# A change to a kernel

A Trainium2 kernel in raw Bass. Each change is traced through the code before it is run; then its result is given, and at the end why.

## The inputs

From the reference program:

~~~python
kernel_name = 'mk_perceiver_d1_seqx_r4_590e2e'
~~~

The reference program's inputs, by name, type and shape:

~~~text
x: float32 [1, 256, 512]
ctx_1024: float32 [1, 4096, 256]
L0_xattn_Wq: float32 [512, 512]
L0_xattn_bq: float32 [512]
L0_xattn_Wk: float32 [256, 512]
L0_xattn_bk: float32 [512]
L0_xattn_Wv: float32 [256, 512]
L0_xattn_bv: float32 [512]
L0_xattn_Wkv_dca: float32 [256, 1024]
L0_xattn_bkv_dca: float32 [1024]
L0_xattn_qn_w: float32 [32]
L0_xattn_qn_b: float32 [32]
L0_xattn_kn_w: float32 [32]
L0_xattn_kn_b: float32 [32]
L0_xattn_kn_dca_w: float32 [32]
L0_xattn_kn_dca_b: float32 [32]
L0_xattn_Wo: float32 [512, 512]
L0_xattn_bo: float32 [512]
L0_attn_W_in: float32 [2320, 512]
L0_attn_conv_w: float32 [1280, 4]
L0_attn_conv_b: float32 [1280]
L0_attn_dt_bias: float32 [16]
L0_attn_A_log: float32 [16]
L0_attn_D: float32 [16]
L0_attn_norm_weight: float32 [1024]
L0_attn_W_out: float32 [512, 1024]
L0_ffn_gate_w: float32 [64, 512]
L0_ffn_mask_up_w: float32 [8, 512, 8]
L0_ffn_gate_proj_w: float32 [8, 352, 512]
L0_ffn_up_proj_w: float32 [8, 352, 512]
L0_ffn_down_proj_w: float32 [8, 512, 352]
L0_ffn_inv_map: int32 [8, 8]
~~~

## The kernel

This version passes the check below. Parts that the changes do not touch are left out, as marked.

~~~python
import concourse.bass as bass
from concourse import mybir
from contextlib import ExitStack
F32 = mybir.dt.float32
F32R = mybir.dt.float32r
I32 = mybir.dt.int32
ALU = mybir.AluOpType
ACT = mybir.ActivationFunctionType
AX = mybir.AxisListType
P = 128
LQ = 256
QT = LQ // P
DM = 512
MC = DM // P
LK = 4096
NDCA = 16
KDIM = 256
KC = KDIM // P
H = 16
HD = 32
G = 4
NG = H // G
NB = 8
TB = LK // P // NB
# ... lines 25 to 27 left out
SCALE = float(HD) ** -0.5
def two_part(t):
    return t.bitcast(F32)
class Pools:
# ... lines 32 to 38 left out
    def sb(self, name, shape, dt=F32):
        return self.ctx.enter_context(self.nc.sbuf_tensor(name, shape, dt))
    def ps(self, name, shape):
        return self.ctx.enter_context(self.nc.psum_tensor(name, shape, F32))
    def sem(self, name):
        self.sems.append(self.nc.alloc_semaphore(name))
        return self.sems[-1]
    def chain(self, eng, name):
        sem, count = self.sem(name), [0]
        def link(ins):
            count[0] += 1
            ins.then_inc(sem, 1)
            eng.wait_ge(sem, count[0])
        return link
def bc(ap, axis, n):
    ap = ap.unsqueeze(axis)
# ... lines 55 to 64 stand in the diff
        aggr = p.sb("x_aggr", [P, QT, 2])
        xr = p.sb("x_rstd", [P, QT])
        mhalf = p.sb("minus_half", [P, 32])
        cin = p.sb("ctx_in", [P, NB, TB, KDIM])
        wkv = p.sb("w_kv", [P, KC, 2 * DM])
        wsp = p.sb("w_kv_parts", [P, 2, KC, 2 * DM], F32R)
# ... lines 71 to 77 stand in the diff
        qb = p.sb("qn_b", [P, HD])
        dw = p.sb("kn_dca_w", [NDCA, HD])
        db = p.sb("kn_dca_b", [NDCA, HD])
        mean = p.sb("w_mean", [P, MC * H])
        q = p.sb("q", [P, QT * H, HD])
        qsq = p.sb("q_sq", [P, QT * H, HD])
        qv = p.sb("q_var", [P, QT * H])
        qs = p.sb("q_stack", [P, QT, H, 3 * HD], F32R)
        spare = cin[:].rearrange("p b t c -> p (b t c)")
        qall = spare[0:3 * HD, 0:H * LQ].rearrange("p (h l) -> p h l", h=H).bitcast(F32R)
# ... lines 88 to 93 stand in the diff
        kdv = p.sb("k_dca_var", [NDCA, H])
        kdb = p.sb("k_dca_blocks", [P, NG, G * NDCA])
        sd = p.sb("s_dca", [P, QT * H, NDCA])
        sm = p.sb("s_dca_max", [P, QT * H])
        ssum = p.sb("s_dca_sum", [P, QT * H])
        mkd = p.sb("mask_k_dca", [P, G, NDCA])
        mvd = p.sb("mask_v_dca", [G * NDCA, G, HD])
        rep = p.sb("repeat_dca", [NDCA, G, NDCA])
# ... lines 102 to 116 stand in the diff
        block = ctx.enter_context(nc.Block())
# ... lines 118 to 143 stand in the diff
            act.dma_start(qb[:], io["L0_xattn_qn_b"].partition_broadcast(P)).then_inc(par_in, 16)
            act.dma_start(dw[:], io["L0_xattn_kn_dca_w"].partition_broadcast(NDCA)).then_inc(par_in, 16)
            act.dma_start(db[:], io["L0_xattn_kn_dca_b"].partition_broadcast(NDCA)).then_inc(par_in, 16)
            for h in range(G):
# ... lines 148 to 163 stand in the diff
                               ACT.Copy).then_inc(qst_ready, 1)
            for i in range(2):
                act.wait_ge(qT_ps, i + 1)
                act.activation(qT[:, 2 * i:2 * i + 2, :], psb[i][:].rearrange("p (c l) -> p c l", c=2), ACT.Copy).then_inc(qT_ready, 1)
# ... lines 168 to 170 left out
        def _(pool):
            link = p.chain(pool, "pool_chain")
            link(pool.memset(keep.ident[:], 0.0))
            link(pool.affine_select(out=keep.ident[:], in_=keep.ident[:], compare_op=ALU.not_equal, fill=1.0, base=0,
                                    pattern=[[-1, P]], channel_multiplier=1))
            pool.memset(mhalf[:], -0.5).then_inc(mask_done, 1)
            pool.wait_ge(mask_done, 1)
            pool.wait_ge(var_ready, 1)
            pool.tensor_tensor(xr[:], xr[:], mhalf[:, 0:QT], ALU.pow).then_inc(rstd_ready, 1)
# ... lines 180 to 196 left out
            pool.memset(keep.eps[:], 0.0).then_inc(mask_done, 1)
            pool.wait_ge(var_ready, 2)
            pool.tensor_tensor(qv[:], qv[:], mhalf[:, 0:QT * H], ALU.pow).then_inc(rstd_ready, 1)
            pool.wait_ge(var_ready, 3)
            pool.tensor_tensor(kdv[:], kdv[:], mhalf[0:NDCA, 0:H], ALU.pow).then_inc(rstd_ready, 1)
# ... lines 202 to 212 stand in the diff
                link(dve.bn_aggr(aggr[:, t, :], stat[:, t, :]))
            dve.tensor_scalar(xr[:], aggr[:, :, 1], 1e-5, None, ALU.add).then_inc(var_ready, 1)
            def low(b):
# ... lines 216 to 277 stand in the diff
            dve.wait_ge(mask_done, 2)
            dve.wait_ge(kdT_ps, 1)
            for g in range(NG):
                dve.tensor_tensor(kdb[:, g, :].rearrange("p (h k) -> p h k", h=G),
                                  bc(psa[0][:, g * NDCA:(g + 1) * NDCA], 1, G), mkd[:], ALU.mult).then_inc(blocks_ready, 1)
            dve.wait_ge(vrep_ps, 1)
            for g in range(NG):
                dve.tensor_tensor(vdb[:, g, :], psa[1][0:G * NDCA, g * P:(g + 1) * P],
                                  mvd[:].rearrange("p h d -> p (h d)"), ALU.mult).then_inc(blocks_ready, 1)
            dve.wait_ge(sd_ps, 1)
            s3 = psa[0][:].rearrange("p (h k) -> p h k", k=NDCA)
            link(dve.tensor_reduce(sm[:], s3, AX.X, ALU.max))
            dve.tensor_tensor(sd[:], s3, bc(sm[:], 2, NDCA), ALU.subtract).then_inc(sdm_ready, 1)
            dve.wait_ge(sde_ready, 1)
            link(dve.tensor_reduce(ssum[:], sd[:], AX.X, ALU.add))
            link(dve.reciprocal(ssum[:], ssum[:]))
            dve.tensor_tensor(sd[:], sd[:], bc(ssum[:], 2, NDCA), ALU.mult).then_inc(pd_ready, 1)
            for i in range(2):
                dve.wait_ge(pdT_ps, i + 1)
                dve.tensor_copy(pdT[:, 2 * i:2 * i + 2, :], psb[i][0:G * NDCA, :].rearrange("p (c l) -> p c l", c=2)).then_inc(pdT_ready, 1)
            for i in range(2):
                dve.wait_ge(cd_ps, i + 1)
                dve.tensor_copy(dcaT[:, 2 * i:2 * i + 2, :], psa[i][:].rearrange("p (c l) -> p c l", c=2)).then_inc(keep.dca_done, 1)
# ... lines 301 to 307 stand in the diff
                for t in range(TB):
# ... lines 309 to 314 stand in the diff
                    last = pe.transpose(psa[c // 2][:, (c % 2) * LQ + t * P:(c % 2) * LQ + (t + 1) * P],
# ... lines 316 to 331 stand in the diff
                    pe.wait_ge(qst_ready, b - 1)
                for hh in range(2):
                    for t in range(QT):
                        last = pe.transpose(psa[b % 2][0:3 * HD, hh * LQ + t * P:hh * LQ + (t + 1) * P],
                                            two_part(qs[:, t, 2 * b + hh, :]), keep.ident[:])
                last.then_inc(qst_ps, 1)
            pe.wait_ge(kdc_ready, 1)
            for g in range(NG):
                for t in range(QT):
                    src = q[:, t * H + g * G:t * H + (g + 1) * G, :].rearrange("p h d -> p (h d)")
                    last = pe.transpose(psb[g // 2][:, (g % 2) * LQ + t * P:(g % 2) * LQ + (t + 1) * P], src, keep.ident[:])
                if g % 2:
                    last.then_inc(qT_ps, 1)
            pe.wait_ge(kd_ready, 1)
            pe.wait_ge(mask_done, 2)
            pe.wait_ge(qst_ready, NB)
# ... lines 348 to 350 left out
            pe.matmul(psa[1][0:G * NDCA, :], rep[:].rearrange("p h k -> p (h k)"), kd[:, DM:], start=True, stop=True).then_inc(vrep_ps, 1)
            pe.wait_ge(blocks_ready, 2 * NG)
            pe.wait_ge(qT_ready, 2)
            for t in range(QT):
                for g in range(NG):
                    at = (t * NG + g) * G * NDCA
# ... lines 357 to 359 left out
            for g in range(NG):
                for t in range(QT):
                    src = sd[:, t * H + g * G:t * H + (g + 1) * G, :].rearrange("p h k -> p (h k)")
                    last = pe.transpose(psb[g // 2][0:G * NDCA, (g % 2) * LQ + t * P:(g % 2) * LQ + (t + 1) * P], src, keep.ident[:])
# ... lines 364 to 366 left out
            for g in range(NG):
                last = pe.matmul(psa[g // 2][:, (g % 2) * LQ:(g % 2 + 1) * LQ], vdb[:, g, :], pdT[:, g, :], start=True, stop=True)
                if g % 2:
                    last.then_inc(cd_ps, 1)
# ... lines 371 to 384 stand in the diff
        kv = p.sb("k_var", [P, NB, TB * G])
        kn = keep.x1[:, 0, :].rearrange("p (t n) -> p t n", t=TB)
        ktf = keep.x1[:, 1, :]
        PR = 4
        pr = p.sb("probs", [P, PR, 2, LQ])
        prs = p.sb("probs_pair_sum", [P, 2, 2 * LQ])
        mx = p.sb("row_max", [P, QT, NB])
# ... lines 392 to 395 left out
        mhalf = p.sb("minus_half2", [P, TB * G])
        epst = p.sb("k_eps", [P, TB * G])
        ones = p.sb("ones_hd", [P, HD])
        ps_e = [p.ps(f"ps_e{i}", [P, 2 * LQ]) for i in range(2)]
        ps_m = [p.ps(f"ps_m{i}", [P, BK]) for i in range(2)]
        ps_o = [p.ps(f"ps_o{i}", [P, 2 * LQ]) for i in range(2)]
        ps_kv = p.ps("ps_kv", [P, BK])
# ... lines 403 to 421 stand in the diff
        def keys_in(b):
            return min(BK, KEYS - b * BK)
        def tile_keys(t):
            return min(P, KEYS - t * P)
# ... lines 426 to 428 left out
        at = lambda k, lag: (k - lag) // 2 if k is not None and k >= lag and (k - lag) % 2 == 0 and (k - lag) // 2 < NB else None
        SQ, RED, POW, NORM, TURN, HIGH, LOW = 2,3,4,8,9,10,11
        TURNS = 2 * NB + LOW
# ... lines 432 to 435 left out
        def stack_high(sp, h, c):
            ks = slice(c * 2 * BK, (c + 1) * 2 * BK)
            hr = slice(h * HD, (h + 1) * HD)
            for row in (0, 2 * HD):
                sp.dma_start(two_part(kst[h % 2][row:row + HD, ks]), two_part(kth[hr, ks])).then_inc(kst_in[h % 2][c], 16)
        def stack_low(sp, h, c):
            ks = slice(c * 2 * BK, (c + 1) * 2 * BK)
            hr = slice(h * HD, (h + 1) * HD)
            sp.dma_start(two_part(kst[h % 2][HD:2 * HD, ks]), two_part(ktl[hr, ks])).then_inc(kst_in[h % 2][c], 16)
        def stack(sp, h, c):
            stack_high(sp, h, c)
            stack_low(sp, h, c)
# ... lines 448 to 472 stand in the diff
                        stack_high(sp, 0, c)
# ... lines 474 to 489 stand in the diff
                stack(sp, 1, c)
                sp.wait_ge(s["v_evac"], 4 * (c + 1))
                copy_v(c)
            group(0, True)
            with sp.Fori(1, NG - 1) as g:
                group(g, True)
# ... lines 496 to 503 stand in the diff
                pool.wait_ge(s["kss_ready"], gp * NB + b + 1)
                pool.tensor_tensor(kv[:, b, :], kv[:, b, :], epst[:], ALU.add).then_inc(s["kvar_ready"], 1)
                pool.wait_ge(s["kvar_ready"], gp * NB + b + 1)
                pool.tensor_tensor(kv[:, b, :], kv[:, b, :], mhalf[:], ALU.pow).then_inc(s["krstd_ready"], 1)
            def group(g, more):
                for h in range(G):
                    n = g * G + h
                    for u in range(UN):
                        k = turn_in(h, u)
                        if more and at(k, POW) is not None:
                            rstd(g + 1, at(k, POW))
                        if u % 2 and u < UN - 1:
                            pair = u // 2
                            pool.wait_ge(s["p_ready"], n * UN + u + 1)
                            wait(pool, "sum_ready", n * 4 + pair // 2)
                            pool.tensor_tensor(prs[:, pair % 2, :], pr[:, (u - 1) % PR].rearrange("p t l -> p (t l)"),
# ... lines 520 to 525 stand in the diff
            group(NG - 1, False)
        @block.scalar
        def _(act):
            def values(gp, hv, first):
                act.wait_ge(s["kv_evac"], gp * HV + hv + 1)
# ... lines 531 to 533 left out
                act.activation(vnew[:, 2 * hv:2 * hv + 2, :].rearrange("p t (h d) -> p t h d", d=HD), src[:, :, :, HD:], ACT.Copy).then_inc(s["v_evac"], 1)
            def square(gp, b):
                act.wait_ge(s["kv_evac"], gp * HV + 2 * b + 2)
                wait(act, "kss_ready", gp * NB + b)
                act.activation(ksq[:], kc[:, b % KR], ACT.Square, scale=HD ** -0.5).then_inc(s["ksq_ready"], 1)
            def high(gp, b, first):
                bank = KTB[first][b % len(KTB[first])]
                act.wait_ge(s["kt_ps"], gp * NB + b + 1)
                wait(act, "ktlo_ready", gp * NB + b)
                if not first and b % 2 == 0:
                    act.wait_ge(kst_in[1][b // 2], gp * 96)
                act.activation(ktf, bank[:], ACT.Identity, bias=keep.knb[:], scale=keep.knw[:]).then_inc(s["ktf_ready"], 1)
                act.activation(kth[:, b * BK:(b + 1) * BK], bank[:], ACT.Identity, bias=keep.knb[:], scale=keep.knw[:]).then_inc(s["kthi_ready"], 1)
            def out_parts(n, h):
# ... lines 548 to 550 left out
                act.activation(o[:], ps_o[h % 2][:], ACT.Copy).then_inc(s["o_ready"], 1)
            def head_out(g, n, h):
# ... lines 553 to 555 left out
                rows = slice(h * HD, (h + 1) * HD)
                act.activation(og[rows].rearrange("p t l -> p (t l)"), ps_o[h % 2][rows, :], ACT.Copy).then_inc(s["og_ready"], 1)
            def group(g, more):
                for h in range(G):
                    n = g * G + h
                    before = isinstance(n, int) and n == 0
                    for u in range(UN):
# ... lines 563 to 577 left out
                        if more and k is not None and k < HV:
                            values(g + 1, k, False)
                        if more and at(k, SQ) is not None:
                            square(g + 1, at(k, SQ))
# ... lines 582 to 588 stand in the diff
                if at(k, SQ) is not None:
                    square(0, at(k, SQ))
                if at(k, HIGH) is not None:
                    high(0, at(k, HIGH), True)
            group(0, True)
            with act.Fori(1, NG - 1) as g:
                group(g, True)
            group(NG - 1, False)
            out_parts(NG * G - 1, G - 1)
            head_out(NG - 1, NG * G - 1, G - 1)
        @block.vector
        def _(dve):
            def evacuate(gp, hv, first):
                dve.wait_ge(s["kv_ps"], gp * HV + hv + 1)
                src = KVB[first][hv % len(KVB[first])][:].rearrange("p (t h e) -> p t h e", t=2, e=2 * HD)
                bias = bc(bg[:].rearrange("p (h e) -> p h e", e=2 * HD), 1, 2)
                if hv % 2 == 0 and not (first and hv // 2 < KR):
                    dve.wait_ge(s["kn_ready"], gp * NB + hv // 2 - KR + 1)
                half = slice(hv % 2 * 2 * G, (hv % 2 + 1) * 2 * G)
                dve.tensor_tensor(kc[:, hv // 2 % KR, half, :].rearrange("p (t h) d -> p t h d", t=2), src[:, :, :, 0:HD],
                                  bias[:, :, :, 0:HD], ALU.add).then_inc(s["kv_evac"], 1)
            def reduce(gp, b):
                dve.wait_ge(s["ksq_ready"], gp * NB + b + 1)
                dve.tensor_reduce(kv[:, b, :], ksq[:], AX.X, ALU.add).then_inc(s["kss_ready"], 1)
            def norm(gp, b):
                dve.wait_ge(s["krstd_ready"], gp * NB + b + 1)
                wait(dve, "kt_ps", gp * NB + b)
                dve.tensor_tensor(kn.rearrange("p t (h d) -> p (t h) d", d=HD), kc[:, b % KR], bc(kv[:, b, :], 2, HD), ALU.mult).then_inc(s["kn_ready"], 1)
            def low(gp, b, first):
                dve.wait_ge(s["kthi_ready"], gp * NB + b + 1)
                if not first and b % 2 == 0:
                    dve.wait_ge(kst_in[1][b // 2], gp * 96)
                ks = slice(b * BK, (b + 1) * BK)
                dve.tensor_tensor(ktl[:, ks], ktf, two_part(kth[:, ks]), ALU.subtract).then_inc(s["ktlo_ready"], 1)
# ... lines 623 to 635 left out
            def minus_max(n):
# ... lines 637 to 641 left out
                dve.tensor_tensor(mp[:, :, 1], nm[:], two_part(mp[:, :, 0]), ALU.subtract).then_inc(s["mp_ready"], 1)
            def max_rows(n, h):
                dve.wait_ge(s["mt_ps"], n + 1)
                dve.tensor_copy(qg[3 * HD:, h, :], ps_m[0][0:2, 0:LQ]).then_inc(s["qm_ready"], 1)
            def normalise(g):
# ... lines 647 to 653 left out
                dve.tensor_tensor(keep.ctxT[:, bass.ts(g, LQ)], og[:, 0, :], og[:, 1, :], ALU.mult).then_inc(s["cx_ready"], 1)
                yield
            def group(g, more):
                for h in range(G):
                    n = g * G + h
                    for u in range(UN):
# ... lines 660 to 670 left out
                            for m in max_units(u, 1):
                                row_max(n + 1, m)
                        if h == 0 and u == 7:
# ... lines 674 to 680 stand in the diff
            for u in range(MXU):
                row_max(0, u)
            minus_max(0)
            max_rows(0, 0)
            group(0, True)
            with dve.Fori(1, NG - 1) as g:
                group(g, True)
            group(NG - 1, False)
            for _ in normalise(NG - 1):
                pass
        @block.tensor
        def _(pe):
            def project(gp, hv, first):
                if hv == 0:
                    pe.wait_ge(s["wg_in"], gp * 32 + 32)
                bank = KVB[first][hv % len(KVB[first])]
                wait(pe, "v_evac", gp * HV + hv + 1 - len(KVB[first]))
# ... lines 698 to 702 left out
                last.then_inc(s["kv_ps"], 1)
            def turn(gp, b, first):
                bank = KTB[first][b % len(KTB[first])]
                pe.wait_ge(s["kn_ready"], gp * NB + b + 1)
                wait(pe, "kthi_ready", gp * NB + b + 1 - len(KTB[first]))
                for t in range(TB):
                    last = pe.transpose(bank[:, t * P:(t + 1) * P], kn[:, t, :], keep.ident[:])
                last.then_inc(s["kt_ps"], 1)
            def max_unit(g, h, n, u):
                kb, t = divmod(u, QT)
                m = keys_in(kb)
                if u == 0:
                    pe.wait_ge(q_in[h], g * 16 + 16)
# ... lines 716 to 754 left out
            def fold(n, h):
                pe.wait_ge(s["o_ready"], n + 1)
                rows = slice(h * HD, (h + 1) * HD)
                pe.matmul(ps_o[h % 2][rows, :], keep.fold[:], o[:], start=True, stop=True).then_inc(s["f_ready"], 1)
# ... lines 759 to 786 left out
                        for m in max_units(u, 1) if ahead else ():
                            unit_of(m)
            def finish(g, n, h):
# ... lines 790 to 796 stand in the diff
                if at(k, TURN) is not None:
                    turn(0, at(k, TURN), True)
            for u in range(MXU):
# ... lines 800 to 805 stand in the diff
            group(NG - 1, False)
            finish(NG - 1, NG * G - 1, G - 1)
            fold(NG * G - 1, G - 1)
def project_attention(nc, io, keep, d_scr):
    with ExitStack() as ctx:
# ... lines 811 to 814 left out
        c = p.sb("ctx_sum", [P, NG * LQ])
        dca = p.sb("dca_again", [P, NG * LQ])
        ps = [p.ps(f"ps_wo{t}", [P, DM]) for t in range(QT)]
        dca_in = p.sem("dca_in")
        wo_in, xb_in, xb_ready, c_ready, wo_ps = (p.sem(n) for n in ("wo_in", "xb_in", "xb_ready", "c_ready", "wo_ps"))
        block = ctx.enter_context(nc.Block())
        @block.sync
        def _(sp):
            sp.dma_start(dca[:], d_scr).then_inc(dca_in, 16)
            sp.dma_start(wo[:], io["L0_xattn_Wo"].rearrange("(c p) n -> p c n", p=P)).then_inc(wo_in, 16)
            sp.dma_start(bo[:], io["L0_xattn_bo"].partition_broadcast(P)).then_inc(xb_in, 16)
            sp.dma_start(x[:], io["x"].rearrange("o (t p) d -> p (o t) d", p=P)).then_inc(xb_in, 16)
        @block.vector
        def _(dve):
            dve.wait_ge(dca_in, 16)
            dve.tensor_tensor(c[:], keep.ctxT[:], dca[:], ALU.add).then_inc(c_ready, 1)
            dve.wait_ge(xb_in, 32)
            dve.tensor_tensor(x[:], x[:], bc(bo[:], 1, QT), ALU.add).then_inc(xb_ready, 1)
            dve.wait_ge(xb_ready, 1)
            for t in range(QT):
                dve.wait_ge(wo_ps, t + 1)
                dve.tensor_tensor(keep.x1[:, t, :], ps[t][:], x[:, t, :], ALU.add).then_inc(keep.x1_ready, 1)
# ... lines 837 to 849 left out
CT = DI // P
XT = (DI + 2 * NS) // P
# ... lines 852 to 862 left out
def load_expert(sp, io, keep, g, j):
    full = (FT - 1) * P
    for n, w, t in (("g", io["L0_ffn_gate_proj_w"], keep.wg[j]), ("u", io["L0_ffn_up_proj_w"], keep.wu[j])):
        sp.dma_start(t[:, 0:FT - 1, :], w[bass.ds(g, 1), 0:full, :].rearrange("o (i p) d -> p (o i) d", p=P)).then_inc(keep.w_in[n, j], 16)
        sp.dma_start(t[0:FI - full, FT - 1, :], w[bass.ds(g, 1), full:, :].rearrange("o p d -> p (o d)")).then_inc(keep.w_in[n, j], 16)
    sp.dma_start(keep.wd[j][:], io["L0_ffn_down_proj_w"][bass.ds(g, 1), :, :].rearrange("o (c p) i -> p (o c) i", p=P)).then_inc(keep.w_in["d", j], 16)
def mixer_projections(nc, io, keep):
    with ExitStack() as ctx:
        p = Pools(nc, ctx)
        stat = p.sb("u_stat", [P, QT, 6])
        aggr = p.sb("u_aggr", [P, QT, 2])
        ur = p.sb("u_rstd", [P, QT])
        un = p.sb("u", [P, QT, DM])
        mhalf = p.sb("minus_half3", [P, QT])
# ... lines 877 to 899 left out
        s = {n: p.sem("m_" + n) for n in names.split()}
        w_in = [p.sem(f"w_rows_in{i}") for i in range(2)]
# ... lines 902 to 905 left out
        def _(sp):
            sp.dma_start(wdt[:], wv[(CT + XT) * P:, :]).then_inc(s["wd_in"], 16)
            rows = wv[0:(CT + XT) * P, :].rearrange("(i j p) d -> i j p d", j=2, p=P)
            for j in range(2):
                sp.dma_start(w[:, j, :], rows[NZ, j]).then_inc(w_in[j], 16)
            sp.dma_start(cw[:], io["L0_attn_conv_w"].rearrange("(c p) k -> p c k", p=P)).then_inc(s["conv_in"], 16)
            sp.dma_start(cb[:], io["L0_attn_conv_b"].rearrange("(c p) -> p c", p=P), allow_slow_non_contiguous=True).then_inc(s["conv_in"], 16)
            sp.dma_start(dtb[:], io["L0_attn_dt_bias"].partition_broadcast(P)).then_inc(keep.mix_par_in, 16)
# ... lines 914 to 918 left out
            def load_w(i, row):
                for j in range(2):
                    sp.wait_ge(s["wT_ps"], 2 * i + j - 1)
                    sp.dma_start(w[:, j, :], rows[row, j]).then_inc(w_in[j], 16)
# ... lines 923 to 980 left out
        def _(dve):
# ... lines 982 to 1000 left out
            def conv(i):
                for k in range(TAPS):
                    for j in range(2):
# ... lines 1004 to 1006 left out
                        if k == 0:
# ... lines 1008 to 1010 left out
                            ins = dve.tensor_scalar(cv[:, j, 0, :], src, taps[:, 0:1], cb[:, bass.ts(m, 1)], ALU.mult, ALU.add)
                        else:
                            dve.wait_ge(s["conv_ready"], (i * TAPS + k - 1) * 2 + j + 1)
                            ins = dve.scalar_tensor_tensor(cv[:, j, k, :], src, taps[:, k:k + 1], cv[:, j, k - 1, :], ALU.mult, ALU.add)
# ... lines 1015 to 1091 left out
def mixer(nc, io, keep):
    with ExitStack() as ctx:
# ... lines 1094 to 1107 left out
        mhalf = p.sb("minus_half4", [P, QT])
# ... lines 1109 to 1272 left out
def route(nc, io, keep):
    with ExitStack() as ctx:
        p = Pools(nc, ctx)
        stat = p.sb("h_stat", [P, QT, 6])
        aggr = p.sb("h_aggr", [P, QT, 2])
        hr = p.sb("h_rstd", [P, QT])
        hn = p.sb("h_norm", [P, QT, DM])
        mhalf = p.sb("minus_half5", [P, QT])
# ... lines 1281 to 1291 left out
        sm = p.sb("router_sum", [P, QT])
# ... lines 1293 to 1451 left out
INNER = [min(P, FI - i * P) for i in range(FT)]
# ... lines 1453 to 1491 left out
def experts(nc, io, keep):
    with ExitStack() as ctx:
# ... lines 1494 to 1509 left out
        rows = INNER
# ... lines 1511 to 1535 left out
        def _(dve):
# ... lines 1537 to 1543 left out
            def turn(g, j, more):
# ... lines 1545 to 1547 left out
                for i in range(FT):
                    r = rows[i]
                    dve.wait_ge(s["sg_ready"], g * FT + i + 1)
                    dve.tensor_tensor(ac[0:r, i, :], sg[0:r, i, :], ps_gu[(j * FT + i) % 2][0:r, LQ:], ALU.mult).then_inc(s["ac_ready"], 1)
# ... lines 1552 to 1554 left out
                    dve.tensor_tensor(al[0:r, i, :], ac[0:r, i, :], two_part(ah[0:r, i, :]), ALU.subtract).then_inc(s["al_ready"], 1)
# ... lines 1556 to 1561 left out
                for t in range(QT):
                    dve.wait_ge(s["y_ps"], g * QT + t + 1)
                    weight = keep.scal[:, bass.ds(g + t * FG, 1)]
                    dve.scalar_tensor_tensor(keep.x1[:, t, :], ps_y[t][:], weight, keep.x1[:, t, :], ALU.mult, ALU.add).then_inc(s["y_read"], 1)
# ... lines 1566 to 1623 left out
def declare_experts(f, keep):
    two = lambda name, shape: [f.sb(f"{name}{i}", shape, F32R) for i in range(2)]
    keep.gh, keep.gl = two("gate_T_hi", [P, MC, FI]), two("gate_T_lo", [P, MC, FI])
    keep.uh, keep.ul = two("up_T_hi", [P, MC, FI]), two("up_T_lo", [P, MC, FI])
    keep.dh, keep.dl = two("down_T_hi", [P, FT, DM]), two("down_T_lo", [P, FT, DM])
    keep.ps_t = [f.ps(f"ps_wt_{i}", [P, DM]) for i in range(2)]
    keep.wt_ps, keep.wt_hi, keep.wt_lo = f.sem("f_wt_ps"), f.sem("f_wt_hi"), f.sem("f_wt_lo")
    keep.hT = f.sb("h_T", [P, MC, LQ])
    keep.muT = f.sb("mask_up_T", [P, DM])
    keep.softz = f.sb("group_softmax_rows", [P, FG * LQ])
    keep.scal = f.sb("group_weight", [P, QT * FG])
    keep.muT_ready, keep.scal_ready, keep.softz_ready = f.sem("muT_ready"), f.sem("scal_ready"), f.sem("softz_ready")
def build_program(nc, io, out):
    with ExitStack() as ctx:
        p = Pools(nc, ctx)
        keep = Keep()
        keep.ident = p.sb("ident", [P, P])
        keep.x1 = p.sb("x1", [P, QT, DM])
        keep.x1_ready, keep.kn_in, keep.dca_done = p.sem("x1_ready"), p.sem("kn_in"), p.sem("dca_done")
        keep.x2_ready = p.sem("x2_ready")
        q_scr = nc.dram_tensor("q_scratch", [3 * HD, H, LQ], F32).ap()
        w_scr = nc.dram_tensor("w_scratch", [P, 2, KC, 2 * DM], F32).ap()
        b_scr = nc.dram_tensor("b_scratch", [P, 2 * DM], F32).ap()
        d_scr = nc.dram_tensor("dca_scratch", [P, NG * LQ], F32).ap()
        with ExitStack() as actx:
# ... lines 1649 to 1652 left out
            keep.knb = a.sb("kn_b", [P, 1])
            keep.ctxT = a.sb("attn_T", [P, NG * LQ])
            with ExitStack() as cctx:
# ... lines 1656 to 1661 stand in the diff
        with ExitStack() as fctx:
            f = Pools(nc, fctx)
            two = lambda name, shape: [f.sb(f"{name}{i}", shape) for i in range(2)]
            keep.wg, keep.wu, keep.wd = two("gate_rows_", [P, FT, DM]), two("up_rows_", [P, FT, DM]), two("down_rows_", [P, MC, FI])
            keep.w_in = {(n, j): f.sem(f"{n}_in{j}") for n in "gud" for j in range(2)}
            with ExitStack() as mctx:
# ... lines 1668 to 1674 left out
                keep.ones = m.sb("ones", [P, P])
# ... lines 1676 to 1678 left out
                keep.mix_par_in, keep.wo_in, keep.dAU_ready = m.sem("mix_par_in"), m.sem("w_out_in"), m.sem("dAU_ready")
# ... lines 1680 to 1684 left out
        with ExitStack() as ectx:
            done = Pools(nc, ectx).sem("done")
            block = ectx.enter_context(nc.Block())
            @block.sync
            def _(sp):
                sp.dma_start(out.rearrange("o (t p) d -> p (o t) d", p=P), keep.x1[:]).then_inc(done, 16)
                sp.wait_ge(done, 16)
# ... lines 1692 to 1701 left out
    io = {n: nc.dram_tensor(n, a.shape, mybir.dt.from_np(a.dtype), kind="ExternalInput").ap() for n, a in arrays.items()}
# ... lines 1703 to 1706 left out
~~~

## The check

Each version is built for the chip and then run in the instruction-level simulator with its race detector on. The run must end, and the outputs must be finite and agree with the reference within bounds. A version can fail by a data race, a semaphore race, a deadlock, NaN or inf, wrong values, a read of memory that it has not written, or a refusal by the build. The simulator fills memory that was never written with NaN and refuses most reads of bytes that still belong to an earlier tile. The race detector takes semaphore waits and drains, with what follows from them, as order. Queue order serves between TensorE's matmuls and transposes, except in the row-tile case below; on another engine it does not order a compute instruction's write after an earlier compute instruction's read, whatever the distance. It also counts as data races, when nothing orders them, two engines on one PSUM bank and 32-partition quadrant, reads included; two matmuls from different row tiles of one tiling mode into one bank and quadrant; and two Pool instructions in which different Q7 cores both read or both write the same 16 partitions, the cores being counted from each operand's start partition. A wait on an engine's compute instruction covers its earlier compute instructions. Most reads of SBUF or PSUM bytes last written under another tensor's name are refused, padding included.

## Change 1, to the kernel above

~~~diff
--- before.py
+++ after.py
@@ -55,10 +55,16 @@
     shape = list(ap.shape)
     shape[axis] = n
     return ap.to_broadcast(shape)
+def load_group_weights(sp, keep, w_scr, b_scr, g):
+    sp.dma_start(two_part(keep.wg[:]), w_scr[:, :, :, bass.ts(g, 2 * P)]).then_inc(keep.wg_in, 16)
+    sp.dma_start(keep.bg[:], b_scr[:, bass.ts(g, 2 * P)]).then_inc(keep.wg_in, 16)
+def load_head_queries(sp, keep, q_scr, g, h):
+    sp.dma_start(two_part(keep.qg[0:3 * HD, h, :]), q_scr[:, bass.ds(g * G + h, 1), :].rearrange("p h l -> p (h l)")).then_inc(keep.q_in[h], 16)
 def prepare_attention(nc, io, keep, q_scr, w_scr, b_scr, d_scr):
     with ExitStack() as ctx:
         p = Pools(nc, ctx)
-        x = p.sb("x_in", [P, QT, DM])
+        x = keep.x1
+        dcaT = keep.ctxT[:].rearrange("p (g l) -> p g l", g=NG)
         xn = p.sb("x_norm", [P, QT, DM])
         xT = p.sb("x_norm_T", [P, MC, LQ])
         stat = p.sb("x_stat", [P, QT, 6])
@@ -71,7 +77,6 @@
         wq = p.sb("w_q", [P, MC, DM])
         bq = p.sb("b_q", [P, DM])
         bkv = p.sb("b_kv", [P, 2 * DM])
-        dcaT = p.sb("dca_T", [P, NG, LQ])
         wd = p.sb("w_dca", [P, KC, 2 * DM])
         bd = p.sb("b_dca", [NDCA, 2 * DM])
         qw = p.sb("qn_w", [P, HD])
@@ -88,6 +93,7 @@
         pdT = spare[0:G * NDCA, H * LQ:(H + 4) * LQ].rearrange("p (g l) -> p g l", g=NG)
         qT = spare[:, (H + 4) * LQ:(H + 8) * LQ].rearrange("p (g l) -> p g l", g=NG)
         vdb = spare[0:G * NDCA, (H + 8) * LQ:(H + 10) * LQ].rearrange("p (g n) -> p g n", g=NG)
+        yd = p.sb("y_dca", [NDCA, KDIM])
         ydT = p.sb("y_dca_T", [P, KC, NDCA])
         kd = p.sb("kv_dca", [NDCA, 2 * DM])
         kdsq = p.sb("k_dca_sq", [NDCA, H, HD])
@@ -102,15 +108,15 @@
         psc = [p.ps(f"ps_ctx{i}", [P, KC, BK]) for i in range(2)]
         psa = [p.ps(f"ps_a{i}", [P, DM]) for i in range(2)]
         psb = [p.ps(f"ps_b{i}", [P, DM]) for i in range(2)]
-        x_in, mask_done, pool_aux = p.sem("x_in_"), p.sem("masks_done"), p.sem("pool_aux")
+        x_in, yd_in, mask_done = p.sem("x_in_"), p.sem("yd_in"), p.sem("masks_done")
         ctx_in = [p.sem(f"ctx_in{b}") for b in range(NB)]
         wkv_in, wq_in, wd_in, par_in = p.sem("wkv_in"), p.sem("wq_in"), p.sem("wd_in"), p.sem("par_in")
         cT_ready, chi_ready, clo_ready = p.sem("cT_ready"), p.sem("chi_ready"), p.sem("clo_ready")
         var_ready, rstd_ready = p.sem("var_ready"), p.sem("rstd_ready")
-        xn_ready, xT_ps, xT_ready = p.sem("xn_ready"), p.sem("xT_ps"), p.sem("xT_ready")
-        wq_ready, q_ps, qc_ready, qsq_ready = p.sem("wq_ready"), p.sem("q_ps"), p.sem("qc_ready"), p.sem("qsq_ready")
-        q_ready, qst_ps, qst_ready, qT_ps, qT_ready = (p.sem(n) for n in ("q_ready", "qst_ps", "qst_ready", "qT_ps", "qT_ready"))
-        wsp_ready, scr_out = p.sem("wsp_ready"), p.sem("scr_out")
+        xn_ready, qh_ready, xT_ps, xT_ready = p.sem("xn_ready"), p.sem("qh_ready"), p.sem("xT_ps"), p.sem("xT_ready")
+        wq_ready, wkc_ready, wsh_ready, wd_ready, ydT_ps, q_ps, qc_ready, qsq_ready = p.sem("wq_ready"), p.sem("wkc_ready"), p.sem("wsh_ready"), p.sem("wd_ready"), p.sem("ydT_ps"), p.sem("q_ps"), p.sem("qc_ready"), p.sem("qsq_ready")
+        qn_ready, q_ready, qst_ps, qst_ready, qT_ps, qT_ready = (p.sem(n) for n in ("qn_ready", "q_ready", "qst_ps", "qst_ready", "qT_ps", "qT_ready"))
+        wsp_ready, scr_out, q_out, d_out = p.sem("wsp_ready"), p.sem("scr_out"), p.sem("q_out"), p.sem("d_out")
         yd_ready, kd_ps, kdc_ready, kdsq_ready, kd_ready = (p.sem(n) for n in ("yd_ready", "kd_ps", "kdc_ready", "kdsq_ready", "kd_ready"))
         kdT_ps, vrep_ps, blocks_ready, sd_ps, sdm_ready, sde_ready = (p.sem(n) for n in ("kdT_ps", "vrep_ps", "blocks_ready", "sd_ps", "sdm_ready", "sde_ready"))
         pd_ready, pdT_ps, pdT_ready, cd_ps = (p.sem(n) for n in ("pd_ready", "pdT_ps", "pdT_ready", "cd_ps"))
@@ -118,26 +124,32 @@
         @block.sync
         def _(sp):
             sp.dma_start(x[:], io["x"].rearrange("o (t p) d -> p (o t) d", p=P)).then_inc(x_in, 16)
+            sp.dma_start(wq[:], io["L0_xattn_Wq"].rearrange("(c p) n -> p c n", p=P)).then_inc(wq_in, 16)
+            sp.dma_start(bq[:], io["L0_xattn_bq"].partition_broadcast(P)).then_inc(wq_in, 16)
             for b in range(NB):
                 src = io["ctx_1024"][0, b * BK:(b + 1) * BK, :].rearrange("(t p) c -> p t c", p=P)
                 sp.dma_start(cin[:, b], src).then_inc(ctx_in[b], 16)
             sp.wait_ge(wsp_ready, 1)
             sp.dma_start(w_scr, two_part(wsp[:])).then_inc(scr_out, 16)
+            sp.dma_start(b_scr, bkv[:]).then_inc(scr_out, 16)
+            sp.wait_ge(scr_out, 32)
+            load_group_weights(sp, keep, w_scr, b_scr, 0)
             sp.wait_ge(qst_ready, NB)
-            sp.dma_start(q_scr, two_part(qall)).then_inc(scr_out, 16)
-            sp.dma_start(b_scr, bkv[:]).then_inc(scr_out, 16)
+            sp.dma_start(q_scr, two_part(qall)).then_inc(q_out, 16)
+            sp.wait_ge(q_out, 16)
+            for h in range(G):
+                load_head_queries(sp, keep, q_scr, 0, h)
             sp.wait_ge(keep.dca_done, 2)
-            sp.dma_start(d_scr, dcaT[:].rearrange("p g l -> p (g l)")).then_inc(scr_out, 16)
-            sp.wait_ge(scr_out, 64)
+            sp.dma_start(d_scr, keep.ctxT[:]).then_inc(d_out, 16)
+            sp.wait_ge(d_out, 16)
         @block.scalar
         def _(act):
             w3 = lambda a: a.rearrange("(c p) n -> p c n", p=P)
+            act.dma_start(yd[:], io["ctx_1024"][0, LK - NDCA:, :]).then_inc(yd_in, 16)
             act.dma_start(wkv[:, :, 0:DM], w3(io["L0_xattn_Wk"])).then_inc(wkv_in, 16)
             act.dma_start(wkv[:, :, DM:], w3(io["L0_xattn_Wv"])).then_inc(wkv_in, 16)
             act.dma_start(bkv[:, 0:DM], io["L0_xattn_bk"].partition_broadcast(P)).then_inc(wkv_in, 16)
             act.dma_start(bkv[:, DM:], io["L0_xattn_bv"].partition_broadcast(P)).then_inc(wkv_in, 16)
-            act.dma_start(wq[:], w3(io["L0_xattn_Wq"])).then_inc(wq_in, 16)
-            act.dma_start(bq[:], io["L0_xattn_bq"].partition_broadcast(P)).then_inc(wq_in, 16)
             act.dma_start(wd[:], w3(io["L0_xattn_Wkv_dca"])).then_inc(wd_in, 16)
             act.dma_start(bd[:], io["L0_xattn_bkv_dca"].partition_broadcast(NDCA)).then_inc(wd_in, 16)
             act.dma_start(qw[:], io["L0_xattn_qn_w"].partition_broadcast(P)).then_inc(par_in, 16)
@@ -148,16 +160,31 @@
                 rows = slice(h * HD, (h + 1) * HD)
                 act.dma_start(keep.knw[rows, :], io["L0_xattn_kn_w"].unsqueeze(1)).then_inc(keep.kn_in, 16)
                 act.dma_start(keep.knb[rows, :], io["L0_xattn_kn_b"].unsqueeze(1)).then_inc(keep.kn_in, 16)
-            for b in range(NB):
+            def high(b):
                 act.wait_ge(cT_ready, b + 1)
                 act.activation(keep.cTh[:, :, b * BK:(b + 1) * BK], psc[b % 2][:], ACT.Copy).then_inc(chi_ready, 1)
+            act.wait_ge(ydT_ps, 1)
+            act.activation(ydT[:], psb[0][:, 0:KC * NDCA].rearrange("p (c k) -> p c k", c=KC), ACT.Copy).then_inc(yd_ready, 1)
+            high(0)
+            high(1)
             for i in range(2):
                 act.wait_ge(xT_ps, i + 1)
                 act.activation(xT[:, 2 * i:2 * i + 2, :], psa[i][:].rearrange("p (c l) -> p c l", c=2), ACT.Copy).then_inc(xT_ready, 1)
+            high(2)
+            act.wait_ge(wkc_ready, 1)
+            act.activation(wsp[:, 0], wkv[:], ACT.Copy).then_inc(wsh_ready, 1)
+            high(3)
             act.wait_ge(qc_ready, 1)
             act.activation(qsq[:], q[:], ACT.Square).then_inc(qsq_ready, 1)
+            high(4)
+            high(5)
             act.wait_ge(kdc_ready, 1)
             act.activation(kdsq[:], kd[:, 0:DM].rearrange("p (h d) -> p h d", d=HD), ACT.Square).then_inc(kdsq_ready, 1)
+            high(6)
+            high(7)
+            act.wait_ge(qn_ready, 1)
+            for i in range(2):
+                act.activation(qs[:].rearrange("p t h e -> p (t h) e")[:, :, i * HD:(i + 1) * HD], q[:], ACT.Copy).then_inc(qh_ready, 1)
             for b in range(NB):
                 act.wait_ge(qst_ps, b + 1)
                 act.activation(qall[:, 2 * b:2 * b + 2, :], psa[b % 2][0:3 * HD, :].rearrange("p (h l) -> p h l", h=2),
@@ -202,11 +229,16 @@
         @block.vector
         def _(dve):
             link = p.chain(dve, "dve_chain")
-            def centre(w, groups):
+            def centre(w, groups, done=None):
                 n = w.shape[0]
                 link(dve.tensor_reduce(mean[0:n, 0:groups], w, AX.X, ALU.add))
                 link(dve.tensor_scalar(mean[0:n, 0:groups], mean[0:n, 0:groups], 1.0 / HD, None, ALU.mult))
-                link(dve.tensor_tensor(w, w, bc(mean[0:n, 0:groups], 2, HD), ALU.subtract))
+                ins = dve.tensor_tensor(w, w, bc(mean[0:n, 0:groups], 2, HD), ALU.subtract)
+                if done is None:
+                    link(ins)
+                else:
+                    ins.then_inc(done, 1)
+                    dve.wait_ge(done, 1)
             dve.wait_ge(x_in, 16)
             for t in range(QT):
                 link(dve.bn_stats(stat[:, t, :], x[:, t, :]))
@@ -216,62 +248,59 @@
                 dve.wait_ge(chi_ready, b + 1)
                 part = slice(b * BK, (b + 1) * BK)
                 dve.tensor_tensor(keep.cTl[:, :, part], psc[b % 2][:], two_part(keep.cTh[:, :, part]), ALU.subtract).then_inc(clo_ready, 1)
+            heads = lambda w: w.rearrange("p (h d) -> p h d", d=HD)
+            dve.wait_ge(rstd_ready, 1)
+            for t in range(QT):
+                dve.tensor_scalar(xn[:, t, :], x[:, t, :], aggr[:, t, 0:1], xr[:, t:t + 1], ALU.subtract, ALU.mult).then_inc(xn_ready, 1)
+            dve.wait_ge(wq_in, 32)
+            centre(wq[:].rearrange("p c (h d) -> p (c h) d", d=HD), MC * H)
+            centre(heads(bq[:]), H, wq_ready)
             low(0)
             low(1)
-            dve.wait_ge(rstd_ready, 1)
-            for t in range(QT):
-                dve.tensor_scalar(xn[:, t, :], x[:, t, :], aggr[:, t, 0:1], xr[:, t:t + 1], ALU.subtract, ALU.mult).then_inc(xn_ready, 1)
-            low(2)
-            low(3)
-            dve.wait_ge(wq_in, 32)
-            centre(wq[:].rearrange("p c (h d) -> p (c h) d", d=HD), MC * H)
-            centre(bq[:].rearrange("p (h d) -> p h d", d=HD), H)
-            low(4)
-            low(5)
             dve.wait_ge(wkv_in, 64)
             centre(wkv[:].rearrange("p c (h e) -> p (c h) e", e=2 * HD)[:, :, 0:HD], KC * H)
-            centre(bkv[:].rearrange("p (h e) -> p h e", e=2 * HD)[:, :, 0:HD], H)
-            low(6)
-            low(7)
-            link(dve.tensor_copy(wsp[:, 0], wkv[:]))
+            centre(bkv[:].rearrange("p (h e) -> p h e", e=2 * HD)[:, :, 0:HD], H, wkc_ready)
+            low(2)
+            dve.wait_ge(wsh_ready, 1)
             dve.tensor_tensor(wsp[:, 1], wkv[:], two_part(wsp[:, 0]), ALU.subtract).then_inc(wsp_ready, 1)
-            tail = slice(LK - NDCA, LK)
-            dve.wait_ge(clo_ready, NB)
-            link(dve.tensor_tensor(ydT[:], two_part(keep.cTh[:, :, tail]), two_part(keep.cTl[:, :, tail]), ALU.add))
             dve.wait_ge(wd_in, 32)
-            kpart = wd[:, :, 0:DM]
             for c in range(KC):
-                centre(kpart[:, c].rearrange("p (h d) -> p h d", d=HD), H)
-            centre(bd[:, 0:DM].rearrange("p (h d) -> p h d", d=HD), H)
-            vb = bd[:, DM:].rearrange("p (h d) -> p h d", d=HD)
-            link(dve.tensor_tensor(vb, vb, bkv[0:NDCA, :].rearrange("p (h e) -> p h e", e=2 * HD)[:, :, HD:], ALU.add))
-            dve.tensor_copy(sm[0:1, 0:1], mean[0:1, 0:1]).then_inc(yd_ready, 1)
+                centre(heads(wd[:, c, 0:DM]), H)
+            centre(heads(bd[:, 0:DM]), H)
+            vb = heads(bd[:, DM:])
+            dve.tensor_tensor(vb, vb, bkv[0:NDCA, :].rearrange("p (h e) -> p h e", e=2 * HD)[:, :, HD:], ALU.add).then_inc(wd_ready, 1)
+            dve.wait_ge(wd_ready, 1)
+            low(3)
             for t in range(QT):
                 dve.wait_ge(q_ps, t + 1)
                 ins = dve.tensor_tensor(q[:, t * H:(t + 1) * H, :].rearrange("p h d -> p (h d)"), psa[t][:], bq[:], ALU.add)
                 link(ins) if t + 1 < QT else ins.then_inc(qc_ready, 1)
-            dve.wait_ge(par_in, 64)
+            low(4)
             dve.wait_ge(qsq_ready, 1)
             link(dve.tensor_reduce(qv[:], qsq[:], AX.X, ALU.add))
             dve.tensor_scalar(qv[:], qv[:], 1.0 / HD, 1e-6, ALU.mult, ALU.add).then_inc(var_ready, 1)
-            dve.wait_ge(rstd_ready, 2)
-            link(dve.tensor_tensor(q[:], q[:], bc(qv[:], 2, HD), ALU.mult))
-            link(dve.tensor_tensor(q[:], q[:], bc(qw[:], 1, QT * H), ALU.mult))
-            link(dve.tensor_tensor(q[:], q[:], bc(qb[:], 1, QT * H), ALU.add))
-            link(dve.tensor_scalar(q[:], q[:], SCALE, None, ALU.mult))
-            qs3 = qs[:].rearrange("p t h e -> p (t h) e")
-            link(dve.tensor_copy(qs3[:, :, 0:HD], q[:]))
-            link(dve.tensor_copy(qs3[:, :, HD:2 * HD], q[:]))
-            dve.tensor_tensor(qs3[:, :, 2 * HD:], q[:], two_part(qs3[:, :, 0:HD]), ALU.subtract).then_inc(q_ready, 1)
+            low(5)
             for i in range(2):
                 dve.wait_ge(kd_ps, i + 1)
                 ins = dve.tensor_tensor(kd[:, i * DM:(i + 1) * DM], psb[i][0:NDCA, :], bd[:, i * DM:(i + 1) * DM], ALU.add)
                 link(ins) if i == 0 else ins.then_inc(kdc_ready, 1)
+            low(6)
             dve.wait_ge(kdsq_ready, 1)
             link(dve.tensor_reduce(kdv[:], kdsq[:], AX.X, ALU.add))
             dve.tensor_scalar(kdv[:], kdv[:], 1.0 / HD, 1e-6, ALU.mult, ALU.add).then_inc(var_ready, 1)
+            dve.wait_ge(par_in, 64)
+            link(dve.tensor_scalar(qw[:], qw[:], SCALE, None, ALU.mult))
+            link(dve.tensor_scalar(qb[:], qb[:], SCALE, None, ALU.mult))
+            low(7)
+            dve.wait_ge(rstd_ready, 2)
+            link(dve.tensor_tensor(q[:], q[:], bc(qv[:], 2, HD), ALU.mult))
+            link(dve.tensor_tensor(q[:], q[:], bc(qw[:], 1, QT * H), ALU.mult))
+            dve.tensor_tensor(q[:], q[:], bc(qb[:], 1, QT * H), ALU.add).then_inc(qn_ready, 1)
+            qs3 = qs[:].rearrange("p t h e -> p (t h) e")
+            dve.wait_ge(qh_ready, 1)
+            dve.tensor_tensor(qs3[:, :, 2 * HD:], q[:], two_part(qs3[:, :, 0:HD]), ALU.subtract).then_inc(q_ready, 1)
             dve.wait_ge(rstd_ready, 3)
-            k3 = kd[:, 0:DM].rearrange("p (h d) -> p h d", d=HD)
+            k3 = heads(kd[:, 0:DM])
             link(dve.tensor_tensor(k3, k3, bc(kdv[:], 2, HD), ALU.mult))
             link(dve.tensor_tensor(k3, k3, bc(dw[:], 1, H), ALU.mult))
             dve.tensor_tensor(k3, k3, bc(db[:], 1, H), ALU.add).then_inc(kd_ready, 1)
@@ -301,7 +330,7 @@
         @block.tensor
         def _(pe):
             pe.wait_ge(mask_done, 1)
-            for b in range(NB):
+            def turn_context(b):
                 pe.wait_ge(ctx_in[b], 16)
                 if b >= 2:
                     pe.wait_ge(clo_ready, b - 1)
@@ -309,6 +338,12 @@
                     for c in range(KC):
                         last = pe.transpose(psc[b % 2][:, c, t * P:(t + 1) * P], cin[:, b, t, c * P:(c + 1) * P], keep.ident[:])
                 last.then_inc(cT_ready, 1)
+            pe.wait_ge(yd_in, 16)
+            for c in range(KC):
+                last = pe.transpose(psb[0][:, c * NDCA:(c + 1) * NDCA], yd[:, c * P:(c + 1) * P], keep.ident[0:NDCA, 0:NDCA])
+            last.then_inc(ydT_ps, 1)
+            turn_context(0)
+            turn_context(1)
             pe.wait_ge(xn_ready, QT)
             for c in range(MC):
                 for t in range(QT):
@@ -316,16 +351,23 @@
                                         xn[:, t, c * P:(c + 1) * P], keep.ident[:])
                 if c % 2:
                     last.then_inc(xT_ps, 1)
+            turn_context(2)
             pe.wait_ge(xT_ready, 2)
-            pe.wait_ge(yd_ready, 1)
+            pe.wait_ge(wq_ready, 1)
             for t in range(QT):
                 for c in range(MC):
                     last = pe.matmul(psa[t][:], xT[:, c, t * P:(t + 1) * P], wq[:, c, :], start=c == 0, stop=c == MC - 1)
                 last.then_inc(q_ps, 1)
+            turn_context(3)
+            pe.wait_ge(yd_ready, 1)
+            pe.wait_ge(wd_ready, 1)
             for i in range(2):
                 for c in range(KC):
                     last = pe.matmul(psb[i][0:NDCA, :], ydT[:, c, :], wd[:, c, i * DM:(i + 1) * DM], start=c == 0, stop=c == KC - 1)
                 last.then_inc(kd_ps, 1)
+            for b in range(4, NB):
+                turn_context(b)
+            pe.wait_ge(qh_ready, 2)
             pe.wait_ge(q_ready, 1)
             for b in range(NB):
                 if b >= 2:
@@ -371,14 +413,12 @@
 def attend(nc, io, keep, q_scr, w_scr, b_scr):
     with ExitStack() as ctx:
         p = Pools(nc, ctx)
-        wg = p.sb("w_group", [P, 2, KC, G * 2 * HD], F32R)
-        bg = p.sb("b_group", [P, G * 2 * HD])
+        wg, bg, qg, q_in = keep.wg, keep.bg, keep.qg, keep.q_in
         kth = p.sb("k_T_hi", [P, LK], F32R)
         ktl = p.sb("k_T_lo", [P, LK], F32R)
         vnew = p.sb("v_new", [P, LK // P, P])
         v = p.sb("v", [P, LK // P, P])
         kst = [p.sb(f"k_stack{i}", [3 * HD + 2, LK], F32R) for i in range(2)]
-        qg = p.sb("q_group", [3 * HD + 2, G, LQ], F32R)
         KR = 4
         kc = p.sb("k_centred", [P, KR, TB * G, HD])
         ksq = p.sb("k_sq", [P, TB * G, HD])
@@ -403,19 +443,18 @@
         ps_kt = p.ps("ps_kt", [P, BK])
         KVB = {True: [ps_kv, ps_o[0]], False: [ps_kv]}
         KTB = {True: [ps_kt, ps_o[1]], False: [ps_kt]}
-        names = ("wg_in consts kv_ps kv_evac v_evac ksq_ready kss_ready kvar_ready krstd_ready kn_ready kt_ps kthi_ready "
+        names = ("consts rows kv_ps kv_evac v_evac ksq_ready kss_ready kvar_ready krstd_ready kn_ready kt_ps kthi_ready "
                  "ktf_ready ktlo_ready ms_ready mx_ready nm_ready mp_hi mp_ready mt_ps qm_ready es_ready p_ready pv_ready "
                  "pair_ready sum_ready o_ready f_ready og_ready rden_ready cx_ready")
         s = {n: p.sem(n) for n in names.split()}
+        s["wg_in"] = keep.wg_in
         kst_in = [[p.sem(f"kst_in{i}_{c}") for c in range(NB // 2)] for i in range(2)]
         v_in = [p.sem(f"v_in{c}") for c in range(NB // 2)]
-        q_in = [p.sem(f"q_in{h}") for h in range(G)]
         block = ctx.enter_context(nc.Block())
         UN = LK // P // 2
         MXU = QT * NB
         HV = 2 * NB
         NC4 = NB // 2
-        NCONST = 6
         def wait(eng, name, value):
             if not (isinstance(value, int) and value <= 0):
                 eng.wait_ge(s[name], value)
@@ -448,25 +487,20 @@
         @block.sync
         def _(sp):
             tiles = LK // P // NC4
-            def load_w(g):
-                sp.dma_start(two_part(wg[:]), w_scr[:, :, :, bass.ts(g, 2 * P)]).then_inc(s["wg_in"], 16)
-                sp.dma_start(bg[:], b_scr[:, bass.ts(g, 2 * P)]).then_inc(s["wg_in"], 16)
             def copy_v(c):
                 part = slice(c * tiles, (c + 1) * tiles)
                 sp.dma_start(v[:, part, :], vnew[:, part, :]).then_inc(v_in[c], 16)
-            def load_q(g, h):
-                sp.dma_start(two_part(qg[0:3 * HD, h, :]), q_scr[:, bass.ds(g * G + h, 1), :].rearrange("p h l -> p (h l)")).then_inc(q_in[h], 16)
             def group(g, more):
                 es = g * G * UN
                 if more:
                     sp.wait_ge(s["kv_ps"], (g + 1) * HV)
-                    load_w(g + 1)
+                    load_group_weights(sp, keep, w_scr, b_scr, g + 1)
                 for h in (2, 3):
                     for c in range(NC4):
                         sp.wait_ge(s["es_ready"], es + (h - 2) * UN + 4 * (c + 1))
                         stack(sp, h, c)
                     if more:
-                        load_q(g + 1, h - 2)
+                        load_head_queries(sp, keep, q_scr, g + 1, h - 2)
                 if more:
                     for c in range(NC4):
                         sp.wait_ge(s["kthi_ready"], (g + 1) * NB + 2 * (c + 1))
@@ -474,16 +508,13 @@
                         sp.wait_ge(s["ktlo_ready"], (g + 1) * NB + 2 * (c + 1))
                         stack_low(sp, 0, c)
                     sp.wait_ge(s["es_ready"], es + 3 * UN)
-                    load_q(g + 1, 2)
+                    load_head_queries(sp, keep, q_scr, g + 1, 2)
                     for c in range(NC4):
                         sp.wait_ge(s["pv_ready"], es + 3 * UN + 4 * (c + 1))
                         copy_v(c)
                         stack(sp, 1, c)
                     sp.wait_ge(s["es_ready"], es + 4 * UN)
-                    load_q(g + 1, 3)
-            load_w(0)
-            for h in range(G):
-                load_q(0, h)
+                    load_head_queries(sp, keep, q_scr, g + 1, 3)
             for c in range(NC4):
                 sp.wait_ge(s["ktlo_ready"], 2 * (c + 1))
                 stack(sp, 0, c)
@@ -496,8 +527,7 @@
             group(NG - 1, False)
         @block.gpsimd
         def _(pool):
-            for n, (t, value) in enumerate(((ones[:], 1.0), (two_part(kst[0][3 * HD:, :]), 1.0), (two_part(kst[1][3 * HD:, :]), 1.0),
-                                            (epst[:], 1e-6), (mhalf[:], -0.5), (o[:], 0.0))):
+            for n, (t, value) in enumerate(((ones[:], 1.0), (epst[:], 1e-6), (mhalf[:], -0.5))):
                 pool.memset(t, value).then_inc(s["consts"], 1)
                 pool.wait_ge(s["consts"], n + 1)
             def rstd(gp, b):
@@ -520,6 +550,10 @@
                                                pr[:, u % PR].rearrange("p t l -> p (t l)"), ALU.add).then_inc(s["pair_ready"], 1)
             for b in range(NB):
                 rstd(0, b)
+            pool.wait_ge(s["krstd_ready"], NB)
+            for i in range(2):
+                pool.memset(two_part(kst[i][3 * HD:, :]), 1.0).then_inc(s["rows"], 1)
+                pool.wait_ge(s["rows"], i + 1)
             group(0, True)
             with pool.Fori(1, NG - 1) as g:
                 group(g, True)
@@ -582,7 +616,6 @@
                         if more and at(k, HIGH) is not None:
                             high(g + 1, at(k, HIGH), False)
             act.wait_ge(keep.kn_in, 16 * 2 * G)
-            act.wait_ge(s["consts"], NCONST)
             for k in range(TURNS):
                 if k < HV:
                     values(0, k, True)
@@ -674,7 +707,6 @@
                             steps = iter(()) if isinstance(g, int) and g == 0 else normalise(g - 1)
                         if h == 0 and u >= 7:
                             next(steps, None)
-            dve.wait_ge(s["consts"], NCONST)
             dve.wait_ge(s["wg_in"], 32)
             for k in range(TURNS):
                 project(0, k, True)
@@ -790,7 +822,6 @@
                 weighted(g, n, h, UN - 2)
                 weighted(g, n, h, UN - 1)
                 sums(n, h, 3)
-            pe.wait_ge(s["consts"], NCONST)
             for k in range(TURNS):
                 if k < HV:
                     project(0, k, True)
@@ -800,6 +831,8 @@
                 max_unit(0, 0, 0, u)
             turn_max(0)
             pe.wait_ge(s["kthi_ready"], NB)
+            pe.wait_ge(s["consts"], 3)
+            pe.wait_ge(s["rows"], 2)
             group(0, True)
             with pe.Fori(1, NG - 1) as g:
                 group(g, True)
@@ -1656,6 +1689,10 @@
                 c = Pools(nc, cctx)
                 keep.cTh = c.sb("ctx_T_hi", [P, KC, LK], F32R)
                 keep.cTl = c.sb("ctx_T_lo", [P, KC, LK], F32R)
+                keep.wg = c.sb("w_group", [P, 2, KC, G * 2 * HD], F32R)
+                keep.bg = c.sb("b_group", [P, G * 2 * HD])
+                keep.qg = c.sb("q_group", [3 * HD + 2, G, LQ], F32R)
+                keep.wg_in, keep.q_in = c.sem("wg_in"), [c.sem(f"q_in{h}") for h in range(G)]
                 prepare_attention(nc, io, keep, q_scr, w_scr, b_scr, d_scr)
                 attend(nc, io, keep, q_scr, w_scr, b_scr)
             project_attention(nc, io, keep, d_scr)
~~~

### Trace

1. Hunks in order.
- Helpers `load_group_weights`, `load_head_queries` are added; `x` becomes `keep.x1`, `dcaT` a view of `keep.ctxT`.
- `yd` [16, 256] is added, plus semaphores `yd_in`, `qh_ready`, `wkc_ready`, `wsh_ready`, `wd_ready`, `ydT_ps`, `qn_ready`, `q_out`, `d_out`; `pool_aux` goes.
- Sync queue: `wq`, `bq` move here; scratch stores are split; group 0 loads happen here.
- ACT: `ydT`, `wsp[:, 0]` and both `qs` copies join it, with `high(b)` spread out.
- DVE: `centre` gains `done`, `low(b)` moves, SCALE goes into `qw`, `qb`.
- PE: `turn_context` is interleaved; `yd` is transposed into `psb[0]`.
- attend: `wg`, `bg`, `qg`, `wg_in`, `q_in` come from `keep`; constants shrink to three, kst rows move to `rows`, and the memset of `o` goes.

2. Does prepare still fit? Outer bytes per partition: ident 512, x1 4096, cTh and cTl 65536, ctxT 4096, giving 74240. Prepare's large tensors: xn 4096, xT 4096, cin 32768, wkv 8192, wsp 16384, wq 8192, bq 2048, bkv 4096, wd 8192, bd 4096, q 4096, qsq 4096, qs 12288, kd 4096, kdsq 2048, kdb 1024, sd 2048, giving 121856. The moved tensors are 4096+1024+4096 = 9216, and yd is 1024. The small ones (stat 48, aggr 16, xr 8, mhalf 128, qw/qb/dw/db 512, mean 256, qv 128, ydT 128, kdv 64, sm 128, ssum 128, mkd 256, mvd 512, rep 256) come to 2568. The total is 208904 against about 212992 usable by the Trainium skill's SBUF page. The remaining 4088 bytes must hold knw, knb and what lines 1649 to 1652 allocate, which is not printed. The net growth is 2048. Attend has the same sum as before. PSUM in prepare is psc 4 banks, psa 2, psb 2: eight, unchanged.

3. Can the interleaving deadlock? PE: yd, tc0, tc1, xT, tc2 (clo 1), q matmuls, tc3 (clo 2), kd matmuls, tc4 (clo 3) to tc7 (clo 6). ACT: ydT, high0, high1, xT, high2, wsp high, high3, qsq, high4, high5, kdsq, high6, high7. DVE: xn, wq, low0, low1, wkv, low2, wsp low, wd, low3, q, low4, qv, low5, kd, low6, kdv, low7.
First trip: low0 needs chi 1, which needs tc0, which waits only on data and ident. `xn_ready` comes before low0, so xT moves. tc2 needs low0; high2 precedes the wait on `wkc_ready`, so low2 gets chi 3. Middle: high3 follows `wsh_ready`; tc3 needs clo 2 and `wq_ready`, both earlier. low3 passes, then `qc_ready` releases qsq, then high4 with tc4, whose `wd_ready` came before low3. low5 needs high5 and tc5 (clo 4). `kdc_ready` comes before low6, and high6 follows kdsq. Last: tc7 needs clo 6, low7 gets chi 8. Pool's var 2 and var 3 come from DVE before it waits on rstd 2 and 3. No cycle.

4. Is a PSUM bank touched by two engines? psc[b % 2]: ACT reads after cT, DVE after `chi_ready` b+1, PE rewrites after clo b-1. psb[0]: PE writes 32 columns, ACT reads after `ydT_ps`, and the kd matmuls wait for `yd_ready` 1. The qT transposes wait for `kdc_ready`. psa: the q matmuls wait for `xT_ready` 2, and the qst transposes wait for `q_ready`, after DVE's q add. Ordered throughout.

5. Are the moved reads ordered? `centre(heads(bq[:]), H, wq_ready)` increments on its last subtract, and wq's centring was linked before, so PE's wait covers both. `wkc_ready` likewise covers wkv and bkv before ACT reads wkv. wsp[:, 1] follows `wsh_ready`. The store of bkv follows `wsp_ready`, and the later `vb` instruction only reads bkv. Mean is rewritten only after the link or `done` wait. q: ACT squares after `qc_ready`; DVE rewrites after `qsq_ready`; both copies wait on `qn_ready`. DVE's residual reads qs 0:32 after `qh_ready` 1 and writes 64:96, while ACT's second copy writes 32:64. PE waits for `qh_ready` 2 and `q_ready`. Scaling qw and qb by SCALE distributes over q*qw + qb, so values agree; each is linked and follows par_in 64.

6. Does the yd transpose read the right rows? It loads context rows 4080 to 4095; the removed code took columns 4080:4096 of cTh + cTl. Shapes: [16, 128] in, [128, 16] out, identity [16, 16]. `yd_in` is 16 for one DMA, and mask_done 1 follows the linked identity.

7. Does reused memory clash? qall, qT, pdT and vdb lie in cin; ACT's first write waits for `qst_ps`, behind all eight turn_context calls on PE. x1 is last read by xn before attend's kn and ktf use it, across the block end. ctxT is stored after dca_done 2, and `d_out` 16 is awaited before that block ends; normalise writes it later.

8. Do the early loads hold? w_scr and b_scr add up to scr_out 32, awaited before the group 0 loads; q_scr has `q_out` 16. The loads may outlive the block, but their targets and semaphores belong to `c`, not `p`. DVE waits for wg_in 32, PE for 32 and q_in[h] 16. Group g+1 loads still produce g*32+32 and g*16+16. No count is doubled, since attend's initial loads are removed.

9. What did the removed constant waits protect? `ones` serves PE, which now waits for `consts` 3 before group 0. epst and mhalf serve Pool itself, after its own waits. `o` is rewritten whole by `act.activation(o[:], ps_o[h % 2][:], ACT.Copy)` before `o_ready` and fold. The kst ones rows start at partition 96; stack writes rows 0 to 95 only. PE waits for rows 2 before group 0. Could max_unit(0, ...) read those rows earlier? Its lines are left out, but qg rows 96:98 are first written by max_rows, after these units, so a 98-row read would already take unwritten qg in the version before. Pool reaches the memsets at krstd 8, which depends on nothing behind PE's `rows` wait.

10. Weighing: the interleaving closes and each moved operand has a producer. The riskiest new access is PE's kst rows 96:98 read, closed by `pe.wait_ge(s["rows"], 2)`. Next is psb[0] reuse, closed by `yd_ready`. Residual risk is the unprinted allocations and a possible hidden use of pool_aux. The forecast is a pass.

Verdict before the run: it passes the check (chance of passing: 85 in 100).

### Result

The version passed the check.

## Why change 1 passed

A near version failed with a data race:

~~~text
RaceCondition: Single-core race (core 0)
READ(q_stack) without proper synchronization with prior op WRITE(q_stack) which is Activation instruction #35, but this READ is only synchronized with Activation instructions through #34.
Prior Instruction I-130 : ACT Activation out=[dt.float32r@q_stack_set+32:[[3072, 128], [96, 32], [1, 32]]] in=[dt.float32@q_set:[[1024, 128], [1, 1024]], 0, 1, 0] func=ActivationFunctionType.Copy  update:S[qh_ready]++1
[cut]
~~~

From that version to this one:

~~~diff
--- before.py
+++ after.py
@@ -368,4 +368,5 @@
             for b in range(4, NB):
                 turn_context(b)
+            pe.wait_ge(qh_ready, 2)
             pe.wait_ge(q_ready, 1)
             for b in range(NB):
@@ -550,4 +551,5 @@
             for b in range(NB):
                 rstd(0, b)
+            pool.wait_ge(s["krstd_ready"], NB)
             for i in range(2):
                 pool.memset(two_part(kst[i][3 * HD:, :]), 1.0).then_inc(s["rows"], 1)
~~~

The easiest place to break was the handoff of `qs` to PE. ACT now makes both high copies, each ending `.then_inc(qh_ready, 1)`: the first fills columns 0:32, the second 32:64. DVE waits only for `qh_ready` 1, because its residual reads columns 0:32 and writes 64:96. Its `q_ready` therefore carries to PE only the first ACT copy, while PE transposes all 96 columns of `qs[:, t, 2 * b + hh, :]`. The added `pe.wait_ge(qh_ready, 2)` covers the second copy.

The near version lacked that wait. Its message names a read of `q_stack` against ACT instruction #35, I-130, which writes at `q_stack_set+32` and increments `qh_ready`. The read was synchronized only through #34, likely the first copy, reached through `q_ready`. The reader's own line is cut; it is likely the PE transpose, since DVE's residual does not read columns 32:64.

The deciding rule comes from the message and the check: a wait on an engine's compute instruction covers its earlier compute instructions, not later ones.

The pair also differs by `pool.wait_ge(s["krstd_ready"], NB)`. The message does not concern it, and its removal alone was not run. The simulator pass settles nothing about the chip.

The trace in hindsight. Step 5 decided it: it separates the two copies by columns and says "PE waits for `qh_ready` 2 and `q_ready`". Step 10 nevertheless ranked the `kst` rows as the riskiest access; the near run exposed the `qs` handoff instead.

Step 8 is false in "Group g+1 loads still produce g*32+32 and g*16+16". With group 0 already counted, they bring the totals to g*32+64 and g*16+32, which match the waits evaluated at g+1.

Step 2's sum recounts to 208904, with lines 1649 to 1652 left out. Step 9 rested on the unprinted body of `max_unit`. The pass settles both doubts, and that of a hidden `pool_aux` use, for the build and simulator.

To carry over. When the parts of one buffer are moved to another engine, compare the last part's semaphore count with what each reader waits for. A consumer signal whose producer waited for only the first part does not cover the second.
